# A change to a kernel

A Trainium2 kernel in raw Bass. Each change is traced through the code before it is run; then its result is given, and at the end why.

## The inputs

The reference program's inputs, by name, type and shape:

~~~text
L0_attn_inp: float32 [8, 512, 128]
L0_attn_W_logA: float32 [16, 1, 8]
L0_attn_b_logA: float32 [16, 1]
L0_attn_W_XBC: float32 [16, 136, 8]
L0_attn_b_XBC: float32 [16, 136]
L0_attn_W_gate: float32 [16, 8, 8]
L0_attn_b_gate: float32 [16, 8]
L0_attn_W_out: float32 [128, 128]
L0_attn_b_out: float32 [128]
L0_ffn_wqkv: float32 [2, 128, 1536]
L0_ffn_q_scale: float32 [2, 64]
L0_ffn_k_scale: float32 [2, 64]
L0_ffn_wo: float32 [2, 512, 128]
L0_ffn_ln_g: float32 [2, 128]
L0_ffn_ln_b: float32 [2, 128]
L0_ffn_w1: float32 [2, 128, 682]
L0_ffn_b1: float32 [2, 682]
L0_ffn_w2: float32 [2, 341, 128]
L0_ffn_b2: float32 [2, 128]
~~~

## The kernel

This version passes the check below. Parts that the changes do not touch are left out, as marked.

~~~python
from contextlib import ExitStack
import concourse.bass as bass
from concourse import mybir
F32 = mybir.dt.float32
BF16 = mybir.dt.bfloat16
ALU = mybir.AluOpType
ACT = mybir.ActivationFunctionType
AX = mybir.AxisListType
NB, T, D = 8, 512, 128
P = 128
NT = T // P
MH, CH, NS = 16, D // 16, 64
PAIRS = MH // 2
HQ = 4
XW = 160
PARTS = 80
EPS = 1e-5
HEADS, DH, WIN, DEPTH = 8, 64, 64, 2
HID = D * 4 * 2 // 3
F_QKV, F_O, F_1 = 0, 1536, 2048
F_2 = F_1 + 2 * HID
F_N = F_2 + 3 * P
FADE_N = (NT - 2) * D
OUT_AT, TURN_AT, TURN1_AT, LOG_A_AT = 1, 5, 8, 10
C_ID, C_CAUSAL, C_MASK, C_MASK0, C_CENTRE, C_NAT, C_OWN, C_HEADS = 0, 128, 256, 384, 512, 640, 768, 1024
C_SCAN = C_HEADS + 2 * MH
C_TAB = C_SCAN + T
C_SEL = C_TAB + 4 * NT * 64
C_NSEL = C_SEL + MH * P
C_N = C_NSEL + MH * P
W_B, W_C, W_X, W_G, W_O, W_LA, W_BB, W_BC, W_BG, W_BLA = 0, 1024, 2048, 2176, 2304, 2432, 2448, 2456, 2464, 2465
W_N = 2466
def mixer_phase(nc, x, wm, rows, consts, X1, XT):
    with ExitStack() as ctx:
        def sb(name, shape, dt=F32):
            return ctx.enter_context(nc.sbuf_tensor(name, shape, dt))
        def sem(name):
            return ctx.enter_context(nc.semaphore(name))
        cst = sb("m_const", [P, C_TAB])
        w = sb("m_w", [P, W_N])
        bias_x = sb("m_bias_x", [P, D])
        bias_o = sb("m_bias_o", [P, D])
        ident_b = sb("m_ident_b", [P, P], BF16)
# ... lines 44 to 51 left out
        centred = [sb(f"m_centred{n}", [P, NT, D]) for n in range(2)]
        csq = [sb(f"m_csq{n}", [P, NT, D]) for n in range(2)]
        square_sums = [sb(f"m_square_sums{n}", [P, NT]) for n in range(2)]
        var_eps = [sb(f"m_var_eps{n}", [P, NT]) for n in range(2)]
        rstd = [sb(f"m_rstd{n}", [P, NT]) for n in range(2)]
        xn = [sb(f"m_xn{n}", [P, NT, D]) for n in range(2)]
        xnT = sb("m_xnT", [P, T])
        log_a = sb("m_log_a", [MH, T])
        cum = sb("m_cum", [MH, T])
        rest1 = sb("m_rest1", [MH, T])
        rest2 = sb("m_rest2", [MH, T])
        part2 = sb("m_part2", [MH, T], BF16)
        cum_parts = sb("m_cum_parts", [P, T], BF16)
# ... lines 65 to 67 left out
        BT = sb("m_BT", [P, PAIRS, T])
        sel_f = BT[:, :, :].rearrange("p a t -> p (a t)")
        CT = sb("m_CT", [P, PAIRS, T])
        decay = sb("m_decay", [P, 4, T])
        AG = sb("m_AG", [P, 4, T])
        B_tok = sb("m_B_tok", [P, NT - 1, PAIRS * P])
        from_start = sb("m_from_start", [P, T])
# ... lines 75 to 77 left out
        gate = sb("m_gate", [P, T])
        y_gated = sb("m_y_gated", [P, T])
        y_inter = sb("m_y_inter", [P, T - P])
        x_plus = sb("m_x_plus", [P, T])
        psP = [ctx.enter_context(nc.psum_tensor(f"m_ring{i}", [P, 512], F32)) for i in range(2)]
        psD = [ctx.enter_context(nc.psum_tensor(f"m_diff{i}", [P, 512], F32)) for i in range(2)]
        psG = [ctx.enter_context(nc.psum_tensor(f"m_G{i}", [P, 512], F32)) for i in range(2)]
        psY = ctx.enter_context(nc.psum_tensor("m_Y", [P, 512], F32))
        psI = ctx.enter_context(nc.psum_tensor("m_I", [P, 512], F32))
# ... lines 87 to 92 left out
        def counted(name, n):
            return name, sem("m_" + name), n
        s_const, s_setup, s_x = sem("m_s_const"), sem("m_s_setup"), sem("m_s_x")
        norm_names = ("mean", "centred", "csq", "ve", "rstd", "xn")
        norm_done = [{k: counted(f"{k}{n}_done", 2 if k in ("mean", "ve") else 1) for k in norm_names} for n in range(2)]
        xT_full, xnT_done = counted("xT_full", 1), counted("xnT_done", 1)
        la_full, la_done, cum_done = counted("la_full", 1), counted("la_done", 1), counted("cum_done", 1)
        part_done = counted("part_done", 4)
        rest_done = counted("rest_done", 2)
        xb_done, xs_done = counted("xb_done", 1), counted("xs_done", 1)
        bc_done, gate_done = counted("bc_done", 2 * PAIRS), counted("gate_done", 1)
        start_done, fade_done = counted("start_done", 1), counted("fade_done", 1)
        diff_full, decay_done = counted("diff_full", MH), counted("decay_done", MH)
        g_full, ag_done, y_full = counted("g_full", MH), counted("ag_done", MH), counted("y_full", MH)
        bt_done, xf_done, delta_done = counted("bt_done", 6), counted("xf_done", 1), counted("delta_done", 3)
        state_done, i_full, mix_done = counted("state_done", 4), counted("i_full", 1), counted("mix_done", 4)
        plus_done, o_full, x1_done = counted("plus_done", 1), counted("o_full", 1), counted("x1_done", 1)
        x1T_full, xT2_done = counted("x1T_full", 1), counted("xT2_done", 1)
        def has(eng, c, s, k=None):
            _, semaphore, n = c
            assert k is None or k > -n
            eng.wait_ge(semaphore, (s + 1) * n + (n if k is None else k))
        read_by = {"X": (xb_done, 1), "gate": (gate_done, 1), "start": (start_done, 1), "fade": (fade_done, 1)}
        read_by |= {k + str(p): (bc_done, 2 * p + i + 1) for p in range(PAIRS) for i, k in enumerate("BC")}
# ... lines 117 to 121 left out
        def ring_wait_free(eng, name, s):
            b, u = ring_use(name)
            before, k = read_by[ring[b::2][u - 1]]
            has(eng, before, s, k if u else k - before[2])
            return psP[b]
        def ring_wait_full(eng, name, s):
            b, u = ring_use(name)
            eng.wait_ge(ring_full[b], (s + 1) * uses[b] + u + 1)
            return psP[b]
        def filled(mm, name):
            mm.then_inc(ring_full[ring_use(name)[0]], 1)
        producers = {
            "pe": [xT_full, la_full, diff_full, g_full, y_full, i_full, o_full, x1T_full],
            "act": [norm_done[0]["csq"], norm_done[1]["csq"], xnT_done, la_done, part_done, xs_done, bc_done, gate_done,
                    start_done, fade_done, decay_done, bt_done, xT2_done],
            "dve": [norm_done[n][k] for n in range(2) for k in ("mean", "centred", "ve", "xn")]
                   + [cum_done, rest_done, xb_done, ag_done, xf_done, delta_done, state_done, mix_done, x1_done],
            "pool": [norm_done[0]["rstd"], norm_done[1]["rstd"], plus_done],
        }
        def credit(eng, who):
            for _, semaphore, n in producers[who]:
                eng.sem_inc(semaphore, n)
        def over_sequences(eng, first, body, last):
            first()
            body(0, False, True)
            with eng.Fori(1, NB - 1) as s:
                body(s, True, True)
            body(NB - 1, True, False)
            last()
        block = ctx.enter_context(nc.Block())
        @block.sync
        def _(sp):
            sp.dma_start(cst[:, :], consts[:, 0:C_TAB]).then_inc(s_const, 16)
            sp.dma_start(w[:, :], wm).then_inc(s_const, 16)
            sp.dma_start(sel_f, consts[:, C_SEL:C_N]).then_inc(s_const, 16)
            sp.dma_start(bias_x[:, :], rows[0:1, :].broadcast_to([P, D])).then_inc(s_const, 16)
            sp.dma_start(bias_o[:, :], rows[1:2, :].broadcast_to([P, D])).then_inc(s_const, 16)
            for s in range(NB):
                if s:
                    sp.wait_ge(s_x, 16 * s)
                sp.dma_start(X1[:, s * NT:(s + 1) * NT, :],
                             x[s].rearrange("(t p) d -> p t d", p=P)).then_inc(s_x, 16)
        @block.tensor
        def _(pe):
            credit(pe, "pe")
            for b in range(2):
                pe.sem_inc(ring_full[b], uses[b])
            pe.wait_ge(s_setup, 9)
            def turn_norm(n, s):
                has(pe, norm_done[n]["xn"], s)
                for t in range(NT):
                    mm = pe.transpose(psI[:, t * P:(t + 1) * P], xn[n][:, t, :], ident)
                mm.then_inc((xT_full, x1T_full)[n][1], 1)
            def turn_first(s):
                has(pe, xT2_done, s - 1, 0)
                has(pe, la_done, s - 1)
                turn_norm(0, s)
            def log_a_of(s):
                has(pe, xnT_done, s)
                pe.matmul(psI[0:MH, :], w[:, W_LA:W_LA + MH], xnT[:, :], start=True, stop=True).then_inc(la_full[1], 1)
            def project_out(s):
                has(pe, mix_done, s)
                for t in range(NT):
                    mm = pe.matmul(psI[:, t * P:(t + 1) * P], y_gated[:, t * P:(t + 1) * P], w[:, W_O:W_O + D],
                                   start=True, stop=True)
                mm.then_inc(o_full[1], 1)
            def turn_second(s):
                has(pe, x1_done, s)
                turn_norm(1, s)
            def intra(h, s):
                g, j = h // HQ, h % HQ
                has(pe, ag_done, s, h + 1)
                if h == 0:
                    has(pe, xs_done, s)
                    has(pe, mix_done, s, 0)
                for c in range(NT):
                    mm = pe.matmul(psY[32 * g:32 * g + 32, c * P:(c + 1) * P],
                                   x_spread[:, c * HQ + g, 32 * j:32 * j + 32], AG[:, h % 4, c * P:(c + 1) * P],
                                   start=(j == 0 and c == 0), stop=(j == HQ - 1), skip_group_check=True)
                mm.then_inc(y_full[1], 1)
            def states(i, s, after):
                if i < 6:
# ... lines 204 to 218 left out
                elif i >= 12 and i < 15:
# ... lines 220 to 233 left out
                    if c == NT - 2:
                        mm.then_inc(i_full[1], 1)
            def first():
                turn_first(0)
                log_a_of(0)
            def body(s, before, after):
                has(pe, xnT_done, s)
                bank = ring_wait_free(pe, "X", s)
                for t in range(NT):
                    mm = pe.matmul(bank[:, t * P:(t + 1) * P], xnT[:, t * P:(t + 1) * P], w[:, W_X:W_X + D],
                                   start=True, stop=True)
                filled(mm, "X")
                for p in range(PAIRS):
                    for k, off in (("B", W_B), ("C", W_C)):
                        bank = ring_wait_free(pe, f"{k}{p}", s)
                        filled(pe.matmul(bank[:, :], w[:, off + p * P:off + (p + 1) * P], xnT[:, :], start=True,
                                         stop=True), f"{k}{p}")
                    if before and p == OUT_AT:
                        project_out(s - 1)
                    if before and p == TURN_AT:
                        turn_second(s - 1)
                bank = ring_wait_free(pe, "gate", s)
                filled(pe.matmul(bank[:, :], w[:, W_G:W_G + D], xnT[:, :], start=True, stop=True), "gate")
                has(pe, part_done, s)
                bank = ring_wait_free(pe, "start", s)
                filled(pe.matmul(bank[:, :], nat_b[0:PARTS, :], cum_parts[0:PARTS, :], start=True, stop=True), "start")
# ... lines 260 to 269 left out
                for h in range(MH):
# ... lines 271 to 283 left out
                    for c in range(NT):
                        cols = slice(c * P, (c + 1) * P)
                        mm = pe.matmul(psD[h % 2][:, cols], cum_parts[0:PARTS, cols], nsel_b[0:PARTS, h, :],
                                       start=False, stop=(c == NT - 1), skip_group_check=True)
                    mm.then_inc(diff_full[1], 1)
                    if after and h == TURN1_AT:
                        turn_first(s + 1)
                    if after and h == LOG_A_AT:
                        log_a_of(s + 1)
                    states(h, s, after)
                    if h:
                        intra(h - 1, s)
                intra(MH - 1, s)
            def last():
                project_out(NB - 1)
                turn_second(NB - 1)
            over_sequences(pe, first, body, last)
        @block.scalar
        def _(act):
            credit(act, "act")
            act.wait_ge(s_const, 80)
            act.activation(ident_b[:, :], cst[:, C_ID:C_ID + P], ACT.Copy).then_inc(s_setup, 1)
            act.activation(nat_b[:, :], cst[:, C_NAT:C_NAT + P], ACT.Copy).then_inc(s_setup, 1)
            act.activation(causal_b[:, :, :], cst[:, C_CAUSAL:C_CAUSAL + P].unsqueeze(1).broadcast_to([P, NT, P]),
                           ACT.Copy).then_inc(s_setup, 1)
            act.activation(heads_b[:, :], cst[:, C_HEADS:C_HEADS + 2 * MH], ACT.Copy).then_inc(s_setup, 1)
            act.activation(sel_b[:, :, :].rearrange("p h i -> p (h i)"), sel_f[:, 0:MH * P], ACT.Copy).then_inc(s_setup, 1)
            act.activation(nsel_b[:, :, :].rearrange("p h i -> p (h i)"), sel_f[:, MH * P:], ACT.Copy).then_inc(s_setup, 1)
            act.wait_ge(s_setup, 9)
            def squares(n, s):
                done = norm_done[n]
                has(act, done["centred"], s)
                has(act, done["ve"], s, -1)
                act.activation(csq[n][:, :, :], centred[n][:, :, :], ACT.Square).then_inc(done["csq"][1], 1)
            def xnT_of(s):
                has(act, xT_full, s)
                act.activation(xnT[:, :], psI[:, :], ACT.Copy).then_inc(xnT_done[1], 1)
            def log_a_of(s):
                has(act, la_full, s)
                has(act, cum_done, s, 0)
                act.activation(log_a[:, :], psI[0:MH, :], ACT.Identity,
                               bias=w[0:MH, W_BLA:W_BLA + 1]).then_inc(la_done[1], 1)
            def second_norm(s):
                has(act, x1T_full, s)
                act.activation(XT[:, bass.ds(s * T, T)], psI[:, :], ACT.Copy).then_inc(xT2_done[1], 1)
            def first():
                squares(0, 0)
                xnT_of(0)
                log_a_of(0)
            def body(s, before, after):
                has(act, cum_done, s)
                has(act, diff_full, s, 0)
                act.activation(cum_parts[0:MH, :], cum[:, :], ACT.Copy).then_inc(part_done[1], 1)
                has(act, xb_done, s)
                has(act, y_full, s, 0)
                has(act, xf_done, s, 0)
                act.activation(x_spread[:, :, :].rearrange("p a (h x) -> p a h x", x=40)[:, :, :, 0:CH],
                               x_biased[:, :].rearrange("p (a h x) -> p a h x", h=HQ, x=CH),
                               ACT.Silu).then_inc(xs_done[1], 1)
                has(act, g_full, s, 0)
                has(act, i_full, s, 0)
                for p in range(PAIRS):
                    for k, off, to in (("B", W_BB, BT), ("C", W_BC, CT)):
                        bank = ring_wait_full(act, f"{k}{p}", s)
                        act.activation(to[:, p, :], bank[:, :], ACT.Silu,
                                       bias=w[:, off + p:off + p + 1]).then_inc(bc_done[1], 1)
                    if p == 1:
                        has(act, rest_done, s, 1)
                        act.activation(part2[:, :], rest1[:, :], ACT.Copy).then_inc(part_done[1], 1)
                        act.activation(cum_parts[32:32 + MH, :], rest1[:, :], ACT.Copy).then_inc(part_done[1], 1)
                    if p == 2 and before:
                        squares(1, s - 1)
                    if p == 4:
                        has(act, rest_done, s, 2)
                        act.activation(cum_parts[64:64 + MH, :], rest2[:, :], ACT.Copy).then_inc(part_done[1], 1)
                    if p == TURN_AT and before:
                        second_norm(s - 1)
                bank = ring_wait_full(act, "gate", s)
                has(act, mix_done, s, 0)
                act.activation(gate[:, :], bank[:, :], ACT.Identity, bias=w[:, W_BG:W_BG + 1]).then_inc(gate_done[1], 1)
                bank = ring_wait_full(act, "start", s)
                act.activation(from_start[:, :], bank[:, :], ACT.Exp).then_inc(start_done[1], 1)
                bank = ring_wait_full(act, "fade", s)
                has(act, state_done, s, 0)
                act.activation(fades[:, :], bank[:, 0:FADE_N + (NT - 1) * MH], ACT.Exp).then_inc(fade_done[1], 1)
                for h in range(MH):
                    has(act, diff_full, s, h + 1)
                    has(act, ag_done, s, h - 3)
                    act.activation(decay[:, h % 4, :], psD[h % 2][:, :], ACT.Exp).then_inc(decay_done[1], 1)
                    if h < 6:
                        bank = ring_wait_full(act, f"Bt{h}", s)
                        has(act, delta_done, s, 0)
                        act.activation(B_tok[:, h // 2, (h % 2) * 512:(h % 2) * 512 + 512], bank[:, :],
                                       ACT.Copy).then_inc(bt_done[1], 1)
                    if after and h == 4:
                        squares(0, s + 1)
                    if after and h == TURN1_AT:
                        xnT_of(s + 1)
                    if after and h == LOG_A_AT:
                        log_a_of(s + 1)
            def last():
                squares(1, NB - 1)
                second_norm(NB - 1)
            over_sequences(act, first, body, last)
        @block.gpsimd
        def _(pool):
            credit(pool, "pool")
            pool.memset(half_neg[:, :], -0.5).then_inc(s_setup, 1)
            pool.memset(cum_parts[:, :], 0.0).then_inc(s_setup, 1)
            pool.memset(x_spread[:, :, :], 0.0).then_inc(s_setup, 1)
            pool.wait_ge(s_setup, 9)
            def inverse_root(n, s):
                has(pool, norm_done[n]["ve"], s)
                pool.tensor_tensor(rstd[n][:, :], var_eps[n][:, :], half_neg[:, :],
                                   ALU.pow).then_inc(norm_done[n]["rstd"][1], 1)
            def body(s, before, after):
                if before:
                    inverse_root(1, s - 1)
                pool.wait_ge(s_x, (s + 1) * 16)
                has(pool, x1_done, s, 0)
                pool.tensor_tensor(x_plus[:, :].rearrange("p (t d) -> p t d", d=D), X1[:, bass.ds(s * NT, NT), :],
                                   bias_o[:, :].unsqueeze(1).broadcast_to([P, NT, D]), ALU.add).then_inc(plus_done[1], 1)
                if after:
                    inverse_root(0, s + 1)
            over_sequences(pool, lambda: inverse_root(0, 0), body, lambda: inverse_root(1, NB - 1))
        @block.vector
        def _(dve):
            credit(dve, "dve")
            dve.wait_ge(s_const, 80)
            dve.wait_ge(s_setup, 9)
            def norm(n, s, step):
                done = norm_done[n]
                tiles = X1[:, bass.ds(s * NT, NT), :]
                def spread(v):
                    return v.unsqueeze(2).broadcast_to([P, NT, D])
                if step == 0:
                    dve.nop(nofuse=True)
                    dve.tensor_reduce(sums[n][:, :], tiles, AX.X, ALU.add).then_inc(done["mean"][1], 1)
                    has(dve, done["mean"], s, 1)
                    dve.tensor_scalar(mean[n][:, :], sums[n][:, :], 1 / D, None, ALU.mult).then_inc(done["mean"][1], 1)
                elif step == 1:
                    has(dve, done["mean"], s)
                    has(dve, done["csq"], s, 0)
                    has(dve, done["xn"], s, 0)
                    dve.tensor_tensor(centred[n][:, :, :], tiles, spread(mean[n][:, :]),
                                      ALU.subtract).then_inc(done["centred"][1], 1)
                elif step == 2:
                    has(dve, done["csq"], s)
                    dve.tensor_reduce(square_sums[n][:, :], csq[n][:, :, :], AX.X, ALU.add).then_inc(done["ve"][1], 1)
                    has(dve, done["ve"], s, 1)
                    dve.tensor_scalar(var_eps[n][:, :], square_sums[n][:, :], 1 / D, EPS, ALU.mult,
                                      ALU.add).then_inc(done["ve"][1], 1)
                else:
                    has(dve, (xnT_done, xT2_done)[n], s, 0)
                    has(dve, done["rstd"], s)
                    dve.tensor_tensor(xn[n][:, :, :], centred[n][:, :, :], spread(rstd[n][:, :]),
                                      ALU.mult).then_inc(done["xn"][1], 1)
            def cumulate(s):
                has(dve, part_done, s, 0)
                has(dve, rest_done, s, 0)
                has(dve, la_done, s)
                dve.tensor_tensor_scan(cum[:, :], cst[0:MH, C_SCAN:C_SCAN + T], log_a[:, :], 0.0, ALU.mult,
                                       ALU.add).then_inc(cum_done[1], 1)
            def combine(s):
                has(dve, i_full, s)
                has(dve, start_done, s)
                dve.tensor_tensor(y_inter[:, :], psI[:, 0:T - P], from_start[:, P:], ALU.mult).then_inc(mix_done[1], 1)
                has(dve, gate_done, s)
                has(dve, mix_done, s, 1)
                dve.tensor_tensor(y_inter[:, :], y_inter[:, :], gate[:, P:], ALU.mult).then_inc(mix_done[1], 1)
                has(dve, y_full, s)
                dve.tensor_tensor(y_gated[:, :], psY[:, :], gate[:, :], ALU.mult).then_inc(mix_done[1], 1)
                has(dve, mix_done, s, 3)
                dve.tensor_tensor(y_gated[:, P:], y_gated[:, P:], y_inter[:, :], ALU.add).then_inc(mix_done[1], 1)
            def add_output(s):
                has(dve, plus_done, s)
                has(dve, o_full, s)
                dve.tensor_tensor(X1[:, bass.ds(s * NT, NT), :], psI[:, :].rearrange("p (t d) -> p t d", d=D),
                                  x_plus[:, :].rearrange("p (t d) -> p t d", d=D), ALU.add).then_inc(x1_done[1], 1)
                has(dve, x1_done, s)
                for step in range(4):
                    norm(1, s, step)
            def states(i, s):
                if i == 0:
                    has(dve, fade_done, s)
                    has(dve, xs_done, s)
                    spread = x_spread[:, 0:(NT - 1) * HQ, :].rearrange("p a (h x) -> p (a h) x", x=40)
                    dve.tensor_tensor(x_fade[:, :, :].rearrange("p c (h x) -> p (c h) x", x=CH), spread[:, :, 0:CH],
                                      fades[:, FADE_N:].unsqueeze(2).broadcast_to([P, (NT - 1) * MH, CH]),
                                      ALU.mult).then_inc(xf_done[1], 1)
                elif 7 <= i < 10:
                    c = i - 7
                    bank = ring_wait_full(dve, f"dS{c}", s)
                    to = state[:, 0, :, :] if c == 0 else delta[:, c, :, :]
                    dve.tensor_tensor(to, bank[:, 0:PAIRS * 32].rearrange("p (a b) -> p a b", b=32), own,
                                      ALU.mult).then_inc(delta_done[1], 1)
                elif i in (10, 11):
                    c = i - 9
# ... lines 482 to 486 left out
                    dve.tensor_tensor(halves(state[:, c, :, :]), halves(state[:, c - 1, :, :]),
                                      fades[:, (c - 1) * D:c * D].rearrange("p (g x) -> p g x", x=32).unsqueeze(2)
                                      .broadcast_to([P, HQ, 2, 32]), ALU.mult).then_inc(state_done[1], 1)
                    has(dve, state_done, s, 2 * c - 1)
                    dve.tensor_tensor(state[:, c, :, :], state[:, c, :, :], delta[:, c, :, :],
                                      ALU.add).then_inc(state_done[1], 1)
            def first():
                dve.wait_ge(s_x, 16)
                for step in range(4):
                    norm(0, 0, step)
                cumulate(0)
            def body(s, before, after):
                if before:
                    combine(s - 1)
                bank = ring_wait_full(dve, "X", s)
                has(dve, xs_done, s, 0)
                dve.tensor_tensor(x_biased[:, :].rearrange("p (t d) -> p t d", d=D), bank[:, :].rearrange("p (t d) -> p t d", d=D),
                                  bias_x[:, :].unsqueeze(1).broadcast_to([P, NT, D]), ALU.add).then_inc(xb_done[1], 1)
                has(dve, part_done, s, 1)
                has(dve, rest_done, s, 0)
                dve.tensor_tensor(rest1[:, :], cum[:, :], cum_parts[0:MH, :], ALU.subtract).then_inc(rest_done[1], 1)
                if before:
                    add_output(s - 1)
                has(dve, part_done, s, 3)
                has(dve, rest_done, s, 1)
                dve.tensor_tensor(rest2[:, :], rest1[:, :], part2[:, :], ALU.subtract).then_inc(rest_done[1], 1)
                for h in range(MH):
                    has(dve, g_full, s, h + 1)
                    has(dve, decay_done, s, h + 1)
                    has(dve, y_full, s, h - 3)
                    dve.tensor_tensor(AG[:, h % 4, :], psG[h % 2][:, :], decay[:, h % 4, :], ALU.mult).then_inc(ag_done[1], 1)
                    states(h, s)
                    if after:
                        if h == 1:
                            dve.wait_ge(s_x, (s + 2) * 16)
                        if h in (1, 2, 4, 6):
                            norm(0, s + 1, (1, 2, 4, 6).index(h))
                        if h == LOG_A_AT + 1:
                            cumulate(s + 1)
            def last():
                combine(NB - 1)
                add_output(NB - 1)
            over_sequences(dve, first, body, last)
def layers_phase(nc, wf, vecs, qk_scales, consts, XT):
    with ExitStack() as ctx:
        def sb(name, shape, dt=F32):
            return ctx.enter_context(nc.sbuf_tensor(name, shape, dt))
        def ps(name):
            return ctx.enter_context(nc.psum_tensor(name, [P, 512], F32))
        def sem(name):
            return ctx.enter_context(nc.semaphore(name))
# ... lines 538 to 563 left out
        PT = sb("f_PT", [P, 8, P])
# ... lines 565 to 580 left out
        def counted(name, n):
            return sem("f_" + name), n
        s_const, s_setup, s_w = sem("f_s_const"), sem("f_s_setup"), sem("f_s_w")
# ... lines 584 to 615 left out
        def credit(eng, who):
            for semaphore, n in producers[who]:
                eng.sem_inc(semaphore, n)
        def has(eng, c, G, k=None):
            l, s = G
            assert k is None or k > -c[1]
            eng.wait_ge(c[0], (l * NB + s + 1) * c[1] + (c[1] if k is None else k))
# ... lines 623 to 642 left out
        def f_slot(l, s, t, n, do):
            if (t, n) in slots:
                name, back = slots[t, n]
                G = seq_back(l, s, back)
# ... lines 647 to 661 left out
        def _(sp):
            sp.dma_start(cst[:, :], consts[:, 0:C_OWN]).then_inc(s_const, 16)
            sp.dma_start(tab[:, :, :, :].rearrange("p a t d -> p (a t d)"), consts[:, C_TAB:C_SEL]).then_inc(s_const, 16)
            credit(sp, "sp")
            def start(l):
                sp.wait_ge(y_done[0], l * NB + 1)
                sp.dma_start(w[:, :], wf[bass.ds(l, 1), :, :].rearrange("a p n -> (a p) n")).then_inc(s_w, 16)
                sp.dma_start(vec[:, :], vecs[bass.ds(l, 1), :, :].rearrange("a p n -> (a p) n")).then_inc(s_w, 16)
                sp.dma_start(scales[:, :, :].rearrange("p a d -> p (a d)"),
                             qk_scales[bass.ds(l, 1), :].broadcast_to([P, 2 * DH])).then_inc(s_w, 16)
            def body(l, s):
                for t in range(NT):
                    now = tile_back(l, s, t, 0)
                    if now:
                        G, u = now
                        has(sp, v_done, G, u + 1)
                        has(sp, pv_full, G, 2 * u - 6)
                        sp.dma_start(V_prev[WIN:P, u, :, :], V_here[0:WIN, u, :, :]).then_inc(shift_done[u][0], 16)
                        if u < NT - 1:
                            has(sp, pv_full, G, 2 * u - 4)
                            sp.dma_start(V_prev[0:WIN, u + 1, :, :], V_here[WIN:P, u, :, :]).then_inc(shift_done[u][0], 16)
            over_layers(sp, body, start)
# ... lines 684 to 903 left out
            def body(l, s):
                for t in range(NT):
                    now = tile_back(l, s, t, 0)
                    if not now:
                        f_slot(l, s, t, 2, half)
                    else:
                        G, u = now
                        for n, i in ((1, 1), (2, 0)):
                            if n == 2:
                                f_slot(l, s, t, 2, half)
                            part = slice(i * 512, (i + 1) * 512)
                            has(pool, sin_done, G, 2 * u + n)
                            has(pool, tk_full, G, u)
                            pool.tensor_tensor(qk_n[:, part], by_cos[:, part], by_sin[:, part],
                                               ALU.add).then_inc(rot_done[0], 1)
                        has(pool, ssq_done, G, 3 * u + 3)
                        has(pool, unit_done, G, u)
                        pool.tensor_tensor(rnorm[:, :], ssq_c[:, :], half_neg[:, :], ALU.pow).then_inc(rnorm_done[0], 1)
                        has(pool, rot_done, G, 2 * u + 2)
                        has(pool, rnorm_done, G, u + 1)
                        heads = qk_n[:, :].rearrange("p (h d) -> p h d", d=DH)
                        pool.tensor_tensor(heads, heads, rnorm[:, :].unsqueeze(2).broadcast_to([P, 2 * HEADS, DH]),
                                           ALU.mult).then_inc(unit_done[0], 1)
# ... lines 927 to 1036 left out
def output_phase(nc, consts, X1, XT, out):
    with ExitStack() as ctx:
        ident = ctx.enter_context(nc.sbuf_tensor("o_ident", [P, P], F32))
        back = ctx.enter_context(nc.sbuf_tensor("o_back", [P, 2, T], F32))
        banks = [ctx.enter_context(nc.psum_tensor(f"o_bank{i}", [P, 512], F32)) for i in range(2)]
        s_id, s_copied, s_turned, s_added, s_out = (ctx.enter_context(nc.semaphore("o_" + n)) for n in
# ... lines 1043 to 1045 left out
        def _(sp):
            sp.dma_start(ident[:, :], consts[:, C_ID:C_ID + P]).then_inc(s_id, 16)
            with sp.Fori(0, NB) as s:
                sp.wait_ge(s_added, s + 3)
                sp.dma_start(out[bass.ds(s, 1)].rearrange("a (t p) d -> p (a t) d", p=P),
                             X1[:, bass.ds(s * NT, NT), :]).then_inc(s_out, 16)
            sp.wait_ge(s_out, 16 * NB)
        @block.scalar
        def _(act):
            act.sem_inc(s_copied, 2)
            with act.Fori(0, NB // 2) as pair:
                for b in range(2):
                    s = pair * 2
                    act.wait_ge(s_turned, s + b + 1)
                    act.activation(back[:, b, :], XT[:, bass.ds((s + b) * T, T)], ACT.Copy).then_inc(s_copied, 1)
        @block.tensor
        def _(pe):
            pe.sem_inc(s_turned, 2)
            pe.wait_ge(s_id, 16)
            with pe.Fori(0, NB // 2) as pair:
                for b in range(2):
                    s = pair * 2
                    pe.wait_ge(s_copied, s + b + 3)
                    pe.wait_ge(s_added, s + b + 1)
                    for t in range(NT):
                        mm = pe.transpose(banks[b][:, t * P:(t + 1) * P], back[:, b, t * P:(t + 1) * P], ident[:, :])
                    mm.then_inc(s_turned, 1)
        @block.vector
        def _(dve):
            dve.sem_inc(s_added, 2)
            with dve.Fori(0, NB // 2) as pair:
                for b in range(2):
                    s = pair * 2
                    dve.wait_ge(s_turned, s + b + 3)
                    x = X1[:, bass.ds((s + b) * NT, NT), :]
                    dve.tensor_tensor(x, banks[b][:, :].rearrange("p (t d) -> p t d", d=D), x, ALU.add).then_inc(s_added, 1)
def program(nc, x, wm, rows, wf, vecs, qk_scales, consts, out):
    with ExitStack() as top:
        X1 = top.enter_context(nc.sbuf_tensor("X1", [P, NB * NT, D], F32))
        XT = top.enter_context(nc.sbuf_tensor("XT", [P, NB * T], F32))
# ... lines 1086 to 1127 left out
def kernel(**inputs):
# ... lines 1129 to 1134 left out
    wm = np.zeros((P, W_N), np.float32)
# ... lines 1136 to 1167 left out
    args = [nc.dram_tensor(k, v.shape, mybir.dt.from_np(v.dtype), kind="ExternalInput").ap() for k, v in arrays.items()]
    out = nc.dram_tensor("out", (NB, T, D), F32, kind="ExternalOutput").ap()
# ... lines 1170 to 1173 left out
~~~

## The check

Each version is built for the chip and then run in the instruction-level simulator with its race detector on. The run must end, and the outputs must be finite and agree with the reference within bounds. A version can fail by a data race, a semaphore race, a deadlock, NaN or inf, wrong values, a read of memory that it has not written, or a refusal by the build. The simulator fills memory that was never written with NaN and refuses most reads of bytes that still belong to an earlier tile.

## Change 1, to the kernel above

~~~diff
--- before.py
+++ after.py
@@ -3,6 +3,7 @@
 from concourse import mybir
 F32 = mybir.dt.float32
 BF16 = mybir.dt.bfloat16
+F32R = mybir.dt.float32r
 ALU = mybir.AluOpType
 ACT = mybir.ActivationFunctionType
 AX = mybir.AxisListType
@@ -28,8 +29,10 @@
 C_SEL = C_TAB + 4 * NT * 64
 C_NSEL = C_SEL + MH * P
 C_N = C_NSEL + MH * P
-W_B, W_C, W_X, W_G, W_O, W_LA, W_BB, W_BC, W_BG, W_BLA = 0, 1024, 2048, 2176, 2304, 2432, 2448, 2456, 2464, 2465
-W_N = 2466
+W_B, W_C, W_G, W_LA = 0, 1024, 2048, 2176
+W_SPLIT = W_LA + MH
+W_X, W_O, W_BB, W_BC, W_BG, W_BLA = (W_SPLIT + n for n in (0, 128, 256, 264, 272, 273))
+W_N = W_BLA + 1
 def mixer_phase(nc, x, wm, rows, consts, X1, XT):
     with ExitStack() as ctx:
         def sb(name, shape, dt=F32):
@@ -37,7 +40,8 @@
         def sem(name):
             return ctx.enter_context(nc.semaphore(name))
         cst = sb("m_const", [P, C_TAB])
-        w = sb("m_w", [P, W_N])
+        w_rest = sb("m_w_rest", [P, W_N - W_SPLIT])
+        w_parts = [sb(f"m_w_part{i}", [P, W_SPLIT], F32R) for i in range(2)]
         bias_x = sb("m_bias_x", [P, D])
         bias_o = sb("m_bias_o", [P, D])
         ident_b = sb("m_ident_b", [P, P], BF16)
@@ -56,6 +60,7 @@
         rstd = [sb(f"m_rstd{n}", [P, NT]) for n in range(2)]
         xn = [sb(f"m_xn{n}", [P, NT, D]) for n in range(2)]
         xnT = sb("m_xnT", [P, T])
+        xnT_parts = [sb(f"m_xnT_part{i}", [P, T], F32R) for i in range(2)]
         log_a = sb("m_log_a", [MH, T])
         cum = sb("m_cum", [MH, T])
         rest1 = sb("m_rest1", [MH, T])
@@ -68,6 +73,7 @@
         BT = sb("m_BT", [P, PAIRS, T])
         sel_f = BT[:, :, :].rearrange("p a t -> p (a t)")
         CT = sb("m_CT", [P, PAIRS, T])
+        w_whole = CT[:, :, :].rearrange("p a t -> p (a t)")[:, 0:W_SPLIT]
         decay = sb("m_decay", [P, 4, T])
         AG = sb("m_AG", [P, 4, T])
         B_tok = sb("m_B_tok", [P, NT - 1, PAIRS * P])
@@ -95,7 +101,7 @@
         s_const, s_setup, s_x = sem("m_s_const"), sem("m_s_setup"), sem("m_s_x")
         norm_names = ("mean", "centred", "csq", "ve", "rstd", "xn")
         norm_done = [{k: counted(f"{k}{n}_done", 2 if k in ("mean", "ve") else 1) for k in norm_names} for n in range(2)]
-        xT_full, xnT_done = counted("xT_full", 1), counted("xnT_done", 1)
+        xT_full, xnT_done, xnT_rest_done = counted("xT_full", 1), counted("xnT_done", 2), counted("xnT_rest_done", 1)
         la_full, la_done, cum_done = counted("la_full", 1), counted("la_done", 1), counted("cum_done", 1)
         part_done = counted("part_done", 4)
         rest_done = counted("rest_done", 2)
@@ -132,10 +138,10 @@
             mm.then_inc(ring_full[ring_use(name)[0]], 1)
         producers = {
             "pe": [xT_full, la_full, diff_full, g_full, y_full, i_full, o_full, x1T_full],
-            "act": [norm_done[0]["csq"], norm_done[1]["csq"], xnT_done, la_done, part_done, xs_done, bc_done, gate_done,
+            "act": [norm_done[0]["csq"], xnT_done, la_done, xs_done, bc_done,
                     start_done, fade_done, decay_done, bt_done, xT2_done],
             "dve": [norm_done[n][k] for n in range(2) for k in ("mean", "centred", "ve", "xn")]
-                   + [cum_done, rest_done, xb_done, ag_done, xf_done, delta_done, state_done, mix_done, x1_done],
+                   + [norm_done[1]["csq"], xnT_rest_done, part_done, gate_done, cum_done, rest_done, xb_done, ag_done, xf_done, delta_done, state_done, mix_done, x1_done],
             "pool": [norm_done[0]["rstd"], norm_done[1]["rstd"], plus_done],
         }
         def credit(eng, who):
@@ -152,7 +158,8 @@
         @block.sync
         def _(sp):
             sp.dma_start(cst[:, :], consts[:, 0:C_TAB]).then_inc(s_const, 16)
-            sp.dma_start(w[:, :], wm).then_inc(s_const, 16)
+            sp.dma_start(w_whole, wm[:, 0:W_SPLIT]).then_inc(s_const, 16)
+            sp.dma_start(w_rest[:, :], wm[:, W_SPLIT:]).then_inc(s_const, 16)
             sp.dma_start(sel_f, consts[:, C_SEL:C_N]).then_inc(s_const, 16)
             sp.dma_start(bias_x[:, :], rows[0:1, :].broadcast_to([P, D])).then_inc(s_const, 16)
             sp.dma_start(bias_o[:, :], rows[1:2, :].broadcast_to([P, D])).then_inc(s_const, 16)
@@ -166,7 +173,11 @@
             credit(pe, "pe")
             for b in range(2):
                 pe.sem_inc(ring_full[b], uses[b])
-            pe.wait_ge(s_setup, 9)
+            pe.wait_ge(s_setup, 11)
+            def product(out, at, n):
+                for i, (wp, xp) in enumerate(((0, 0), (0, 1), (1, 0))):
+                    mm = pe.matmul(out, w_parts[wp][:, at:at + n], xnT_parts[xp][:, :], start=(i == 0), stop=(i == 2))
+                return mm
             def turn_norm(n, s):
                 has(pe, norm_done[n]["xn"], s)
                 for t in range(NT):
@@ -177,12 +188,12 @@
                 has(pe, la_done, s - 1)
                 turn_norm(0, s)
             def log_a_of(s):
-                has(pe, xnT_done, s)
-                pe.matmul(psI[0:MH, :], w[:, W_LA:W_LA + MH], xnT[:, :], start=True, stop=True).then_inc(la_full[1], 1)
+                has(pe, xnT_rest_done, s)
+                product(psI[0:MH, :], W_LA, MH).then_inc(la_full[1], 1)
             def project_out(s):
                 has(pe, mix_done, s)
                 for t in range(NT):
-                    mm = pe.matmul(psI[:, t * P:(t + 1) * P], y_gated[:, t * P:(t + 1) * P], w[:, W_O:W_O + D],
+                    mm = pe.matmul(psI[:, t * P:(t + 1) * P], y_gated[:, t * P:(t + 1) * P], w_rest[:, W_O - W_SPLIT:W_O - W_SPLIT + D],
                                    start=True, stop=True)
                 mm.then_inc(o_full[1], 1)
             def turn_second(s):
@@ -238,22 +249,24 @@
                 log_a_of(0)
             def body(s, before, after):
                 has(pe, xnT_done, s)
+                has(pe, xnT_rest_done, s)
                 bank = ring_wait_free(pe, "X", s)
                 for t in range(NT):
-                    mm = pe.matmul(bank[:, t * P:(t + 1) * P], xnT[:, t * P:(t + 1) * P], w[:, W_X:W_X + D],
+                    mm = pe.matmul(bank[:, t * P:(t + 1) * P], xnT[:, t * P:(t + 1) * P], w_rest[:, W_X - W_SPLIT:W_X - W_SPLIT + D],
                                    start=True, stop=True)
                 filled(mm, "X")
+                if before:
+                    intra(MH - 1, s - 1)
                 for p in range(PAIRS):
                     for k, off in (("B", W_B), ("C", W_C)):
                         bank = ring_wait_free(pe, f"{k}{p}", s)
-                        filled(pe.matmul(bank[:, :], w[:, off + p * P:off + (p + 1) * P], xnT[:, :], start=True,
-                                         stop=True), f"{k}{p}")
+                        filled(product(bank[:, :], off + p * P, P), f"{k}{p}")
                     if before and p == OUT_AT:
                         project_out(s - 1)
                     if before and p == TURN_AT:
                         turn_second(s - 1)
                 bank = ring_wait_free(pe, "gate", s)
-                filled(pe.matmul(bank[:, :], w[:, W_G:W_G + D], xnT[:, :], start=True, stop=True), "gate")
+                filled(product(bank[:, :], W_G, D), "gate")
                 has(pe, part_done, s)
                 bank = ring_wait_free(pe, "start", s)
                 filled(pe.matmul(bank[:, :], nat_b[0:PARTS, :], cum_parts[0:PARTS, :], start=True, stop=True), "start")
@@ -293,15 +306,15 @@
                     states(h, s, after)
                     if h:
                         intra(h - 1, s)
-                intra(MH - 1, s)
             def last():
+                intra(MH - 1, NB - 1)
                 project_out(NB - 1)
                 turn_second(NB - 1)
             over_sequences(pe, first, body, last)
         @block.scalar
         def _(act):
             credit(act, "act")
-            act.wait_ge(s_const, 80)
+            act.wait_ge(s_const, 96)
             act.activation(ident_b[:, :], cst[:, C_ID:C_ID + P], ACT.Copy).then_inc(s_setup, 1)
             act.activation(nat_b[:, :], cst[:, C_NAT:C_NAT + P], ACT.Copy).then_inc(s_setup, 1)
             act.activation(causal_b[:, :, :], cst[:, C_CAUSAL:C_CAUSAL + P].unsqueeze(1).broadcast_to([P, NT, P]),
@@ -309,31 +322,30 @@
             act.activation(heads_b[:, :], cst[:, C_HEADS:C_HEADS + 2 * MH], ACT.Copy).then_inc(s_setup, 1)
             act.activation(sel_b[:, :, :].rearrange("p h i -> p (h i)"), sel_f[:, 0:MH * P], ACT.Copy).then_inc(s_setup, 1)
             act.activation(nsel_b[:, :, :].rearrange("p h i -> p (h i)"), sel_f[:, MH * P:], ACT.Copy).then_inc(s_setup, 1)
-            act.wait_ge(s_setup, 9)
-            def squares(n, s):
-                done = norm_done[n]
+            act.activation(w_parts[0][:, :], w_whole, ACT.Copy).then_inc(s_setup, 1)
+            act.wait_ge(s_setup, 11)
+            def squares(s):
+                done = norm_done[0]
                 has(act, done["centred"], s)
                 has(act, done["ve"], s, -1)
-                act.activation(csq[n][:, :, :], centred[n][:, :, :], ACT.Square).then_inc(done["csq"][1], 1)
+                act.activation(csq[0][:, :, :], centred[0][:, :, :], ACT.Square).then_inc(done["csq"][1], 1)
             def xnT_of(s):
                 has(act, xT_full, s)
+                act.activation(xnT_parts[0][:, :], psI[:, :], ACT.Copy).then_inc(xnT_done[1], 1)
                 act.activation(xnT[:, :], psI[:, :], ACT.Copy).then_inc(xnT_done[1], 1)
             def log_a_of(s):
                 has(act, la_full, s)
                 has(act, cum_done, s, 0)
                 act.activation(log_a[:, :], psI[0:MH, :], ACT.Identity,
-                               bias=w[0:MH, W_BLA:W_BLA + 1]).then_inc(la_done[1], 1)
+                               bias=w_rest[0:MH, W_BLA - W_SPLIT:W_BLA - W_SPLIT + 1]).then_inc(la_done[1], 1)
             def second_norm(s):
                 has(act, x1T_full, s)
                 act.activation(XT[:, bass.ds(s * T, T)], psI[:, :], ACT.Copy).then_inc(xT2_done[1], 1)
             def first():
-                squares(0, 0)
+                squares(0)
                 xnT_of(0)
                 log_a_of(0)
             def body(s, before, after):
-                has(act, cum_done, s)
-                has(act, diff_full, s, 0)
-                act.activation(cum_parts[0:MH, :], cum[:, :], ACT.Copy).then_inc(part_done[1], 1)
                 has(act, xb_done, s)
                 has(act, y_full, s, 0)
                 has(act, xf_done, s, 0)
@@ -343,25 +355,14 @@
                 has(act, g_full, s, 0)
                 has(act, i_full, s, 0)
                 for p in range(PAIRS):
-                    for k, off, to in (("B", W_BB, BT), ("C", W_BC, CT)):
+                    for k, off, to in (("B", W_BB - W_SPLIT, BT), ("C", W_BC - W_SPLIT, CT)):
                         bank = ring_wait_full(act, f"{k}{p}", s)
                         act.activation(to[:, p, :], bank[:, :], ACT.Silu,
-                                       bias=w[:, off + p:off + p + 1]).then_inc(bc_done[1], 1)
-                    if p == 1:
-                        has(act, rest_done, s, 1)
-                        act.activation(part2[:, :], rest1[:, :], ACT.Copy).then_inc(part_done[1], 1)
-                        act.activation(cum_parts[32:32 + MH, :], rest1[:, :], ACT.Copy).then_inc(part_done[1], 1)
-                    if p == 2 and before:
-                        squares(1, s - 1)
-                    if p == 4:
-                        has(act, rest_done, s, 2)
-                        act.activation(cum_parts[64:64 + MH, :], rest2[:, :], ACT.Copy).then_inc(part_done[1], 1)
+                                       bias=w_rest[:, off + p:off + p + 1]).then_inc(bc_done[1], 1)
                     if p == TURN_AT and before:
                         second_norm(s - 1)
-                bank = ring_wait_full(act, "gate", s)
+                bank = ring_wait_full(act, "start", s)
                 has(act, mix_done, s, 0)
-                act.activation(gate[:, :], bank[:, :], ACT.Identity, bias=w[:, W_BG:W_BG + 1]).then_inc(gate_done[1], 1)
-                bank = ring_wait_full(act, "start", s)
                 act.activation(from_start[:, :], bank[:, :], ACT.Exp).then_inc(start_done[1], 1)
                 bank = ring_wait_full(act, "fade", s)
                 has(act, state_done, s, 0)
@@ -376,13 +377,12 @@
                         act.activation(B_tok[:, h // 2, (h % 2) * 512:(h % 2) * 512 + 512], bank[:, :],
                                        ACT.Copy).then_inc(bt_done[1], 1)
                     if after and h == 4:
-                        squares(0, s + 1)
+                        squares(s + 1)
                     if after and h == TURN1_AT:
                         xnT_of(s + 1)
                     if after and h == LOG_A_AT:
                         log_a_of(s + 1)
             def last():
-                squares(1, NB - 1)
                 second_norm(NB - 1)
             over_sequences(act, first, body, last)
         @block.gpsimd
@@ -391,7 +391,7 @@
             pool.memset(half_neg[:, :], -0.5).then_inc(s_setup, 1)
             pool.memset(cum_parts[:, :], 0.0).then_inc(s_setup, 1)
             pool.memset(x_spread[:, :, :], 0.0).then_inc(s_setup, 1)
-            pool.wait_ge(s_setup, 9)
+            pool.wait_ge(s_setup, 11)
             def inverse_root(n, s):
                 has(pool, norm_done[n]["ve"], s)
                 pool.tensor_tensor(rstd[n][:, :], var_eps[n][:, :], half_neg[:, :],
@@ -409,8 +409,10 @@
         @block.vector
         def _(dve):
             credit(dve, "dve")
-            dve.wait_ge(s_const, 80)
-            dve.wait_ge(s_setup, 9)
+            dve.wait_ge(s_const, 96)
+            dve.wait_ge(s_setup, 10)
+            dve.tensor_tensor(w_parts[1][:, :], w_whole, w_parts[0][:, :].bitcast(F32), ALU.subtract).then_inc(s_setup, 1)
+            dve.wait_ge(s_setup, 11)
             def norm(n, s, step):
                 done = norm_done[n]
                 tiles = X1[:, bass.ds(s * NT, NT), :]
@@ -438,23 +440,30 @@
                     has(dve, done["rstd"], s)
                     dve.tensor_tensor(xn[n][:, :, :], centred[n][:, :, :], spread(rstd[n][:, :]),
                                       ALU.mult).then_inc(done["xn"][1], 1)
+            def rest_of_xnT(s):
+                has(dve, xnT_done, s)
+                has(dve, gate_done, s - 1)
+                dve.tensor_tensor(xnT_parts[1][:, :], psI[:, :], xnT_parts[0][:, :].bitcast(F32),
+                                  ALU.subtract).then_inc(xnT_rest_done[1], 1)
             def cumulate(s):
                 has(dve, part_done, s, 0)
                 has(dve, rest_done, s, 0)
                 has(dve, la_done, s)
                 dve.tensor_tensor_scan(cum[:, :], cst[0:MH, C_SCAN:C_SCAN + T], log_a[:, :], 0.0, ALU.mult,
                                        ALU.add).then_inc(cum_done[1], 1)
-            def combine(s):
-                has(dve, i_full, s)
-                has(dve, start_done, s)
-                dve.tensor_tensor(y_inter[:, :], psI[:, 0:T - P], from_start[:, P:], ALU.mult).then_inc(mix_done[1], 1)
-                has(dve, gate_done, s)
-                has(dve, mix_done, s, 1)
-                dve.tensor_tensor(y_inter[:, :], y_inter[:, :], gate[:, P:], ALU.mult).then_inc(mix_done[1], 1)
-                has(dve, y_full, s)
-                dve.tensor_tensor(y_gated[:, :], psY[:, :], gate[:, :], ALU.mult).then_inc(mix_done[1], 1)
-                has(dve, mix_done, s, 3)
-                dve.tensor_tensor(y_gated[:, P:], y_gated[:, P:], y_inter[:, :], ALU.add).then_inc(mix_done[1], 1)
+            def combine(s, step):
+                if step == 0:
+                    has(dve, i_full, s)
+                    has(dve, start_done, s)
+                    dve.tensor_tensor(y_inter[:, :], psI[:, 0:T - P], from_start[:, P:], ALU.mult).then_inc(mix_done[1], 1)
+                    has(dve, gate_done, s)
+                    has(dve, mix_done, s, 1)
+                    dve.tensor_tensor(y_inter[:, :], y_inter[:, :], gate[:, P:], ALU.mult).then_inc(mix_done[1], 1)
+                else:
+                    has(dve, y_full, s)
+                    dve.tensor_tensor(y_gated[:, :], psY[:, :], gate[:, :], ALU.mult).then_inc(mix_done[1], 1)
+                    has(dve, mix_done, s, 3)
+                    dve.tensor_tensor(y_gated[:, P:], y_gated[:, P:], y_inter[:, :], ALU.add).then_inc(mix_done[1], 1)
             def add_output(s):
                 has(dve, plus_done, s)
                 has(dve, o_full, s)
@@ -463,6 +472,10 @@
                 has(dve, x1_done, s)
                 for step in range(4):
                     norm(1, s, step)
+                    if step == 1:
+                        has(dve, norm_done[1]["centred"], s)
+                        dve.tensor_tensor(csq[1][:, :, :], centred[1][:, :, :], centred[1][:, :, :],
+                                          ALU.mult).then_inc(norm_done[1]["csq"][1], 1)
             def states(i, s):
                 if i == 0:
                     has(dve, fade_done, s)
@@ -494,22 +507,36 @@
                 dve.wait_ge(s_x, 16)
                 for step in range(4):
                     norm(0, 0, step)
+                rest_of_xnT(0)
                 cumulate(0)
             def body(s, before, after):
+                has(dve, fade_done, s, 0)
+                has(dve, diff_full, s, 0)
+                has(dve, rest_done, s, 0)
+                dve.tensor_copy(cum_parts[0:MH, :], cum[:, :]).then_inc(part_done[1], 1)
                 if before:
-                    combine(s - 1)
+                    combine(s - 1, 0)
                 bank = ring_wait_full(dve, "X", s)
                 has(dve, xs_done, s, 0)
                 dve.tensor_tensor(x_biased[:, :].rearrange("p (t d) -> p t d", d=D), bank[:, :].rearrange("p (t d) -> p t d", d=D),
                                   bias_x[:, :].unsqueeze(1).broadcast_to([P, NT, D]), ALU.add).then_inc(xb_done[1], 1)
                 has(dve, part_done, s, 1)
-                has(dve, rest_done, s, 0)
                 dve.tensor_tensor(rest1[:, :], cum[:, :], cum_parts[0:MH, :], ALU.subtract).then_inc(rest_done[1], 1)
                 if before:
+                    combine(s - 1, 1)
+                has(dve, rest_done, s, 1)
+                dve.tensor_copy(part2[:, :], rest1[:, :]).then_inc(part_done[1], 1)
+                dve.tensor_copy(cum_parts[32:32 + MH, :], rest1[:, :]).then_inc(part_done[1], 1)
+                has(dve, part_done, s, 2)
+                dve.tensor_tensor(rest2[:, :], rest1[:, :], part2[:, :], ALU.subtract).then_inc(rest_done[1], 1)
+                has(dve, rest_done, s, 2)
+                dve.tensor_copy(cum_parts[64:64 + MH, :], rest2[:, :]).then_inc(part_done[1], 1)
+                if before:
                     add_output(s - 1)
-                has(dve, part_done, s, 3)
-                has(dve, rest_done, s, 1)
-                dve.tensor_tensor(rest2[:, :], rest1[:, :], part2[:, :], ALU.subtract).then_inc(rest_done[1], 1)
+                bank = ring_wait_full(dve, "gate", s)
+                has(dve, mix_done, s, 0)
+                dve.tensor_scalar(gate[:, :], bank[:, :], w_rest[:, W_BG - W_SPLIT:W_BG - W_SPLIT + 1], None,
+                                  ALU.add).then_inc(gate_done[1], 1)
                 for h in range(MH):
                     has(dve, g_full, s, h + 1)
                     has(dve, decay_done, s, h + 1)
@@ -521,10 +548,13 @@
                             dve.wait_ge(s_x, (s + 2) * 16)
                         if h in (1, 2, 4, 6):
                             norm(0, s + 1, (1, 2, 4, 6).index(h))
+                        if h == TURN1_AT:
+                            rest_of_xnT(s + 1)
                         if h == LOG_A_AT + 1:
                             cumulate(s + 1)
             def last():
-                combine(NB - 1)
+                combine(NB - 1, 0)
+                combine(NB - 1, 1)
                 add_output(NB - 1)
             over_sequences(dve, first, body, last)
 def layers_phase(nc, wf, vecs, qk_scales, consts, XT):
~~~

### Trace

1. The diff, hunk by hunk.
   - Adds `F32R`. The weight columns are reordered into `W_SPLIT` = 2176+16 = 2192 split columns and a rest of 274.
   - `w` becomes `w_rest`, with `w_parts[0..1]` and `xnT_parts[0..1]` in F32R. `w_whole` is a view of `CT`.
   - `xnT_done` counts 2, and `xnT_rest_done` is new. Credits of `csq1`, `part_done` and `gate_done` move to "dve".
   - Sync issues one more DMA. `s_const` waits become 96 and `s_setup` waits 11 (10 on DVE).
   - PE: `product` makes three matmuls. `intra(15)` moves to the next body, after "X".
   - ACT: loses the three `cum_parts` writes, `part2`, `squares(1)` and `gate`. It gains the `w_parts[0]` and `xnT_parts[0]` copies.
   - DVE: gains those removed blocks, plus `w_parts[1]` and `rest_of_xnT`; `combine` is split in two.

2. Setup. `s_setup` gets seven ACT increments, three from pool and one from DVE, so 11. The DVE wait at 10 needs all seven ACT and all three pool increments, since its own comes later. `w_parts[0]` is therefore written before the subtraction reads it. Six DMAs before the X1 loads give 96. `w_whole` takes 2192 of the 4096 columns of `CT`, and ACT's first write of `CT` follows its wait for 11. This closes.

3. Operands. `rest_of_xnT` has one PSUM input, one SBUF input and an F32R SBUF output; all start at partition 0. `product` writes 512 fp32 columns, one bank, with start on the first of three. `psI[0:MH]` is within one bank. Net SBUF growth is 1096 + 17536 + 4096 − 9864 = 12864 bytes per partition. The full total cannot be formed because allocations are left out. The largest printed tiles (X1, XT, BT and CT, 16 KiB each, B_tok 12 KiB) stay far from 208 KiB.

4. psI and the two halves of xnT. Do ACT and DVE touch psI together? ACT makes two copies, each incrementing `xnT_done`; DVE waits `has(dve, xnT_done, s)`, which at s=0 is 2+2 = 4, credit 2 plus both copies. Then PE's `log_a_of` waits `xnT_rest_done`, so the bank's next writer follows the DVE read. The next transposes wait `la_done`. No collision.
   Overwriting `xnT_parts[1]`: `has(dve, gate_done, s - 1)` stands after the last product of s−1. At s=0 it waits for 1, the credit. Overwriting `xnT_parts[0]` waits `xT_full`, incremented by a PE transpose issued behind those products; matmuls complete in program order according to the Trainium skill's TensorE page. Closed.

5. `intra(15, s-1)` after "X" of s. Is there a cycle? DVE reaches x_biased after `combine(s-1, 0)`, which needs `i_full` and `start_done`, both from body s−1. PE fills X, then does `intra(15)` on `ag_done` of s−1. ACT's x_spread write waits `has(act, y_full, s, 0)`, so all 16 of s−1. DVE's `combine(s-1, 1)` waits the same. PE's `project_out(s-1)` at p=1 waits `mix_done`, which DVE gives before `add_output`. PE's "start" waits `part_done`, all given before `add_output`. The gate is read by DVE after `add_output`, whose `o_full` comes at p=1. In the last trip `last()` issues `intra(15)`. No cycle shows; the ring's `ring_use` lines are left out.

6. `gate` and `from_start`. ACT takes `has(act, mix_done, s, 0)` before the Exp into `from_start`; DVE waits the same before the gate. Both readers in `combine(s-1)` are covered. `csq[1]` is preceded by `has(dve, norm_done[1]["centred"], s)`, and step 2 waits csq. The split's y_inter read waits `mix_done` 1, and the final add waits 3. These hold.

7. The removed ACT block. It had `has(act, cum_done, s)`, then `diff_full`, then the copy of `cum`. The new DVE block has
   `has(dve, fade_done, s, 0)`, `has(dve, diff_full, s, 0)`, `has(dve, rest_done, s, 0)`, then `dve.tensor_copy(cum_parts[0:MH, :], cum[:, :])`.
   The `cum_done` wait did not move with the copy. The writer is the scan in `cumulate`, `...tensor_tensor_scan(cum[:, :], ...).then_inc(cum_done[1], 1)`, now on the same queue. Is the read ordered behind it by anything else?

8. Trip s=0. `first()` ends with `cumulate(0)`: waits `part_done` ≥ 4 (credit 4), `rest_done` ≥ 2 (credit 2), `la_done` ≥ 2, then the scan is issued. `body(0)` follows at once: `fade_done` ≥ 1, met by ACT's credit; `diff_full` ≥ 16, met by PE's credit; `rest_done` ≥ 2, met by DVE's own credit. None of the three depends on the scan. The `tensor_copy` is the very next datapath instruction, reading all 512 columns of `cum` on 16 partitions.
   Does queue order suffice? The Trainium skill's VectorE page says the drain does not make a same-engine read after write safe, and that a copy directly behind its writer saw the tail columns stale; a semaphore wait or an intervening op removes it. Here there is neither. The code elsewhere waits for its own results, as in `has(dve, mix_done, s, 3)`. This stays open and is a fault.

9. Later trips. `cumulate(s+1)` runs at h=11, after AG 11; AG 12 to 15 then stand between. `decay_done` 16 needs only `ag_done` for AG 0..11, which are before the scan. The waits that free psG are left out, so whether `g_full` 16 carries a later AG is not decided. Trip 0 does not depend on that.

10. The rest of the moved chain. rest1 waits `part_done` 1, part2 waits `rest_done` 1, rest2 waits `part_done` 2, the last copy waits `rest_done` 2. The old content of `cum_parts` is guarded by `fade_done` and `diff_full` of s−1. `cumulate(s+1)` waits all four `part_done`. So only the first link, scan to copy, lacks its wait.

11. Weighing. No cycle, illegal operand or wrong count was found. The unordered scan and copy on `cum` is met on every schedule in sequence 0, since only credits are waited on. The race detector should name that pair before any value comparison is reached, so a data race is the forecast.

Verdict before the run: it fails with a data race (chance of passing: 7 in 100).

### Result

The version failed with a data race.

~~~text
RaceCondition: Single-core race (core 0)
READ(m_cum) without proper synchronization with prior op WRITE(m_cum) which is DVE instruction #9, but this READ is only synchronized with DVE instructions through #8.
Prior Instruction I-2258 : DVE TensorScalarPtr wait:S[m_la_done]>=2 out=[dt.float32@m_cum_set:[[512, 16], [1, 512]]] in=[dt.float32@m_const_set+1056:[[1568, 16], [1, 512]], 0, dt.float32@m_log_a_set:[[512, 16], [1, 512]]] op0=AluOpType.mult reverse0=False op1=AluOpType.add reverse1=False apply_transpose=False is_tensor_scalar_addr=False is_scalar_tensor_tensor=True is_tensor_tensor_scan=True negate_second_output=False  update:S[m_cum_done]++1
Current Instruction I-2262 : DVE TensorCopy wait:S[m_rest_done]>=2 out=[dt.bfloat16@m_cum_parts_set:[[512, 16], [1, 512]]] in=[dt.float32@m_cum_set:[[512, 16], [1, 512]]]  update:S[m_part_done]++1
~~~

## Trying a fix

Steps 7 and 8 found this fault. The message's I-2258 is the scan that writes `m_cum`, DVE instruction #9; I-2262 is the copy into `m_cum_parts`, synchronized only through #8. The copy needs a wait for the scan's own `m_cum_done` increment.

~~~diff
--- before.py
+++ after.py
@@ -511,4 +511,5 @@
                 cumulate(0)
             def body(s, before, after):
+                has(dve, cum_done, s)
                 has(dve, fade_done, s, 0)
                 has(dve, diff_full, s, 0)
~~~

In sequence s the wait asks for s + 2: one credit plus s + 1 scans. `cumulate(s)` stands earlier on the DVE queue, so its scan supplies the last count and no cycle arises. `rest1` reads `cum` behind the same wait. No memory is added. The remaining risk is a second fault that this early stop hid, in the left-out ring or state lines or in the F32R products; the printed waits for the other moved blocks recount correctly. Chance of passing: 84 in 100.

The patched version passed the check.

The run confirms that the wait for `cum_done` removes the reported race and that no second fault visible to the check stood behind it; the patched version was not run on a chip. The patch cures the fault and keeps all of the change. Left-out lines were exercised only as part of the whole, and no other printed place shows the same slip.

## Why change 1 failed

The rule that decides the case is that queue order does not protect a read after write between two VectorE instructions. It is in the Trainium skill's VectorE page. Before the change, the copy stood on the Activation queue behind `has(act, cum_done, s)`, and `rest1` read `cum` only after that copy's `part_done`. The page's stale columns were measured on trn2 for a copy of the tail of a tile just written; whether this copy, which reads all 512 columns of `cum`, would be harmed on a chip is not shown.

The trace in hindsight. The forecast of a data race was right. Steps 7 and 8 decided it and hold. Step 9 is false where it says that `decay_done` 16 needs only `ag_done` for AG 0..11. The last Exp also waits for `diff_full` 16, which PE gives in iteration 15, behind `intra(13, s)` and its wait for `ag_done` 14, and AG 13 stands behind the scan on the DVE queue. The next body's `has(dve, diff_full, s, 0)` asks for that same count, so the printed lines already order the later trips, whatever frees psG. Step 5 left the ring's `ring_use` lines open; step 3's space verdict was partly a guess, since the total cannot be formed. The pass of the patched version, with one added line, settles for the simulator that no deadlock, build refusal or further race visible to the check lay behind the first fault. It settles nothing on a chip.

To carry over. When an instruction moves to the queue of the engine that produces its input, check that the wait on the producer's semaphore moved with it, and count whether the remaining waits are already met by initial credits on the first trip.
